# A change to a kernel

A Trainium2 kernel in raw Bass. Each change is traced through the code before it is run; then its result is given, and at the end why.

## The inputs

From the reference program:

~~~python
kernel_name = 'mk_conv_preact_d2_conv_nchw256_r2_5adcac'
_drawn_inputs = setup_inputs
def setup_inputs(seed: int=0):
    np.random.seed(seed)
    _w = jnp.asarray
    def _rec_inputs():
        import jax
        import jax.numpy as jnp
        _gk = jax.random.key(seed)
        x = -0.0003929 + 0.9999 * jax.random.normal(jax.random.fold_in(_gk, 1), (16, 128, 32, 32), jnp.float32)
        return x
    x = _rec_inputs()
    def _L0_conv_setup():
        import jax, jax.numpy as jnp
        import numpy as np
        from jax import lax
        BN_EPS = 1e-05
        key = jax.random.key(seed)
        ks = jax.random.split(key, 4)
        B, C1, H, W = (16, 128, 32, 32)
        E, C2, K = (4, 128, 3)
        x = jax.random.normal(ks[0], (B, C1, H, W), dtype=jnp.float32)
        w_route = jax.random.normal(ks[1], (E, C1), dtype=jnp.float32) * 0.02
        b_route = jnp.zeros((E,), dtype=jnp.float32)
        w_experts = jax.random.normal(ks[2], (E, C2, C1, K, K), dtype=jnp.float32) * 0.02
        bn_gamma = jnp.ones((C2,), dtype=jnp.float32)
        bn_beta = jnp.zeros((C2,), dtype=jnp.float32)
        bn_mean = jnp.zeros((C2,), dtype=jnp.float32)
        bn_var = jnp.ones((C2,), dtype=jnp.float32)
        return {'x': x, 'w_route': w_route, 'b_route': b_route, 'w_experts': w_experts, 'bn_gamma': bn_gamma, 'bn_beta': bn_beta, 'bn_mean': bn_mean, 'bn_var': bn_var}
    _L0_conv_all = _L0_conv_setup()
    _L0_conv_in = {k: v for k, v in _L0_conv_all.items() if k in ('w_route', 'b_route', 'w_experts', 'bn_gamma', 'bn_beta', 'bn_mean', 'bn_var')}
    del _L0_conv_all
    def _L1_conv_setup():
        import jax, jax.numpy as jnp
        import numpy as np
        key = jax.random.key(seed)
        kx, kw = jax.random.split(key)
        x = jax.random.normal(kx, (32, 128, 56, 56), dtype=jnp.float32)
        W = jax.random.normal(kw, (128, 128, 3, 3), dtype=jnp.float32)
        return {'x': x, 'W': W}
    _L1_conv_all = _L1_conv_setup()
    _L1_conv_in = {k: v for k, v in _L1_conv_all.items() if k in ('W',)}
    del _L1_conv_all
    return {'x': x, 'L0_conv_w_route': _L0_conv_in['w_route'], 'L0_conv_b_route': _L0_conv_in['b_route'], 'L0_conv_w_experts': _L0_conv_in['w_experts'], 'L0_conv_bn_gamma': _L0_conv_in['bn_gamma'], 'L0_conv_bn_beta': _L0_conv_in['bn_beta'], 'L0_conv_bn_mean': _L0_conv_in['bn_mean'], 'L0_conv_bn_var': _L0_conv_in['bn_var'], 'L1_conv_W': _L1_conv_in['W']}
def setup_inputs(seed=0):
    import zlib
    import numpy as np
    out = dict(_drawn_inputs(seed))
    spreads = {'L0_conv_b_route': (0.0, 0.381),
     'L0_conv_bn_gamma': (1.0, 0.2),
     'L0_conv_bn_beta': (0.0, 0.1),
     'L0_conv_bn_mean': (0.0, 0.1),
     'L0_conv_bn_var': (1.0, 0.2)}
    factors = {'L0_conv_w_route': 52.774}
    for name, (base, spread) in spreads.items():
        noise = np.random.default_rng([zlib.crc32(name.encode()), seed]).standard_normal(out[name].shape)
        drawn = base * np.exp(spread * noise) if base else spread * noise
        out[name] = jnp.asarray(drawn.astype(out[name].dtype))
    for name, factor in factors.items():
        out[name] = (out[name] * factor).astype(out[name].dtype)
    return out
~~~

## The kernel

This version passes the check below. Parts that the changes do not touch are left out, as marked.

~~~python
from contextlib import ExitStack
import numpy as np
import concourse.bass as bass
from concourse import mybir
F32 = mybir.dt.float32
F16 = mybir.dt.float16
I32 = mybir.dt.int32
ALU = mybir.AluOpType
ACT = mybir.ActivationFunctionType
B, C, H, W = 16, 128, 32, 32
E, K = 4, 3
HW = H * W
GSIZE = 4
PH = H + 2
KCO = K * C
BANK = 512
GN_EPS = 1e-5
BN_EPS = 1e-5
ACT_SCALE = 256.0
ROOT_HW = 32.0
TILES, TROWS = H // 4, 4
# ... lines 22 to 27 left out
DIRECT_PARTS = ((G1, (1,)), (G1, (0, 2)), (G0, (0, 1, 2)), (G2, (0, 1, 2)))
TAP_ORDER = (4, 3, 5, 1, 0, 2, 7, 6, 8)
MID, IN = 0, 1
LAG = 3
CHAINS = B + LAG
# ... lines 33 to 39 stand in the diff
    out_v = out.rearrange("b c h w -> b c (h w)")
    we_v = w_experts.rearrange("p k e x o -> p k e (x o)")
    x_quarters = x.rearrange("b c (s h) w -> b s c (h w)", s=QUARTERS)
    ws_v = w_sign.rearrange("p y x o -> p (y x o)")
    with ExitStack() as ctx:
        def sb(name, shape, dt=F32):
            return ctx.enter_context(nc.sbuf_tensor(name, shape, dt))
        def psum(name, shape):
            return ctx.enter_context(nc.psum_tensor(name, shape, F32))
        def sem(name):
            return ctx.enter_context(nc.semaphore(name))
        X = sb("X", [C, B * HW])
        we = sb("we", [C, E, K, KCO])
        U = [sb(f"U{p}", [C, K, KCO]) for p in range(RING)]
        UM = [sb(f"UM{p}", [C, 4, KCO]) for p in range(2)]
        even = sb("even", [C, 2, KCO])
        xn = [sb(f"xn{p}", [C, PH, W]) for p in range(RING)]
        e_rows = sb("e_rows", [C, TILES, TROWS, W])
# ... lines 58 to 80 left out
        bn_full = sb("bn_full", [C, 1])
        bn_mscale = sb("bn_mscale", [C, 1])
        bn_shift = sb("bn_shift", [C, 1])
        bn_direct = sb("bn_direct", [C, 1])
# ... lines 85 to 92 stand in the diff
        var = sb("var", [C, CHAINS, 2])
        dev = sb("dev", [C, B])
        dev2 = sb("dev2", [C, CHAINS, 2])
        spread = sb("spread", [C, CHAINS, 2])
        ve = sb("ve", [C, CHAINS, 2])
        rstd = sb("rstd", [C, CHAINS, 2])
        nbias = sb("nbias", [C, CHAINS, 2])
        ysum = sb("ysum", [C, B])
        zr = sb("zr", [C, B])
        pooled = sb("pooled", [C, B, E])
        th = sb("th", [C, B, E])
        route = sb("route", [C, B, E])
        pb = psum("pb", [C, TILES, 2, W])
        pa = psum("pa", [C, TILES, 2, W])
# ... lines 107 to 109 left out
        ps = psum("ps", [C, BANK])
# ... lines 111 to 115 left out
        zeroed = sem("zeroed")
# ... lines 117 to 122 left out
        route_prm_ready = sem("route_prm_ready")
        ws_ready = sem("ws_ready")
        parts_ready = sem("parts_ready")
        agg_ready = sem("agg_ready")
        nm_in_ready = sem("nm_in_ready")
        nm_mid_ready = sem("nm_mid_ready")
        var_in_ready = sem("var_in_ready")
        var_mid_ready = sem("var_mid_ready")
        gnm_ready = sem("gnm_ready")
        dev_ready = sem("dev_ready")
        dev2_ready = sem("dev2_ready")
        spread_ready = sem("spread_ready")
        gvar_ready = sem("gvar_ready")
        ve_ready = sem("ve_ready")
        rstd_ready = sem("rstd_ready")
        nbias_mid_ready = sem("nbias_mid_ready")
        nbias_in_ready = sem("nbias_in_ready")
        zr_ready = sem("zr_ready")
        pooled_ready = sem("pooled_ready")
# ... lines 142 to 148 stand in the diff
        kernel_ready = sem("kernel_ready")
        e_ready = sem("e_ready")
        f_ready = sem("f_ready")
        v_ready = sem("v_ready")
        direct_ready = sem("direct_ready")
        m_ready = sem("m_ready")
        minus_ready = sem("minus_ready")
        sums_ready = sem("sums_ready")
        outer_ready = sem("outer_ready")
# ... lines 158 to 163 stand in the diff
        lo_ready = sem("lo_ready")
        conv_ready = sem("conv_ready")
        evacuated = sem("evacuated")
        h_stored = [sem(f"h_stored{i}") for i in range(B - LATE)]
        out_added = [sem("out_added0"), sem("out_added1")]
# ... lines 169 to 175 stand in the diff
            n = HW // QUARTERS
            return img(0)[:, q * n:(q + 1) * n]
        def flat(ap):
            return ap.rearrange("p a b -> p (a b)")
        def flat3(ap):
            return ap.rearrange("p t k w -> p (t k w)")
        def wait(eng, s, n):
            if n > 0:
                eng.wait_ge(s, n)
# ... lines 185 to 190 left out
        def kernel_part(u, part):
            g, taps = DIRECT_PARTS[part]
            row = u[:, g, :].rearrange("p (k n) -> p k n", k=K)
            return row[:, taps[0]:taps[-1] + 1:max(taps[-1] - taps[0], 2) if len(taps) == 2 else 1, :]
        def direct_bank(i):
            return (pc, pd)[i + 2 - ND]
        def cols(c):
            return (IN if c < LAG else MID), (2 if c < B else 1)
        def small_bank(c):
            return pc[:, c - 1, :] if c in (1, 2) else ps[:]
        def gnm(c, a, b):
            return small_bank(c)[:, 2 * c + a:2 * c + b]
        def gvar(c, a, b):
            return small_bank(c)[:, 64 + 2 * c + a:64 + 2 * c + b]
        def logits(c):
            return small_bank(c)[:, 128 + E * c:128 + E * (c + 1)]
        def dma_added_before(i):
            return sum(1 for j in range(i % 2, i, 2) if j not in DVE_RESIDUAL)
        def h_before(i):
            return sum(1 for j in DVE_RESIDUAL if j < i)
        def wait_h(eng, i):
            if i == B - 1:
                eng.wait_ge(h_ready, h_before(i) + 2)
            elif i in DVE_RESIDUAL:
                eng.wait_ge(h_ready, h_before(i) + 1)
            else:
# ... lines 217 to 222 stand in the diff
            if i == B - 1:
                return ((BANK, BANK + BANK // 2), (0, BANK), (BANK + BANK // 2, HW))
            return ((0, BANK), (BANK, HW))
        def conv_psum(first, last):
            bank = first // BANK
            if last - first < BANK and last == HW:
# ... lines 229 to 234 left out
        def _(sp):
            def load(i):
                sp.dma_start(img(i), x_v[i, :, :]).then_inc(x_loaded[i], 16)
            def load_row(slot, row):
                sp.dma_start(we[:, :, slot, :], we_v[:, row, :, :]).then_inc(we_loaded[slot], 16)
# ... lines 240 to 265 left out
        def _(pool):
# ... lines 267 to 271 left out
            def residual(i):
                pool.wait_ge(silu_ready, silus(i))
                g.dma_start(img(i), flat3(y[i % 2][:]), accum_op=ALU.add).then_inc(added[i % 2], 16)
# ... lines 275 to 300 left out
        def _(pe):
            mm_ = nc.tensor.matmul
            def warm(products):
                for n in range(products):
                    mm_(pd[:, 0, 0:C], ones[:], ones[:], start=True, stop=True)
            def group_means(c):
                a, b = cols(c)
                if b > IN:
                    pe.wait_ge(nm_in_ready, c + 1)
                if a == MID:
                    pe.wait_ge(nm_mid_ready, c - LAG + 1)
                if c > 2:
                    wait(pe, nbias_mid_ready, c - LAG)
                    pe.wait_ge(nbias_in_ready, min(c, B))
                    pe.wait_ge(dev_ready, min(c, B))
                    pe.wait_ge(th_ready, min(c, B))
                mm_(gnm(c, a, b), gsum[:], nm[:, c, a:b], start=True, stop=True).then_inc(gnm_ready, 1)
            def group_vars(c):
                a, b = cols(c)
                pe.wait_ge(spread_ready, columns_to(c))
                mm_(gvar(c, a, b), gmat[:], spread[:, c, a:b], start=True, stop=True).then_inc(gvar_ready, 1)
            def route_logits(i):
                pe.wait_ge(pooled_ready, i + 1)
                mm_(logits(i), ones[:], pooled[:, i, :], start=True, stop=True).then_inc(logits_ready, 1)
            def direct_part(i, part, half):
# ... lines 326 to 332 stand in the diff
                for kx in taps:
                    c0, c1 = reach(kx, 0, W, W)
                    mm = mm_(rows[:, r0 - half * (H // 2):r1 - half * (H // 2), c0:c1],
                             U[i % RING][:, slot, kx * C:(kx + 1) * C],
                             xn[i % RING][:, r0 + ky:r1 + ky, c0 + kx - 1:c1 + kx - 1],
                             start=(part == 0), stop=(last and kx == taps[-1]))
# ... lines 339 to 346 left out
            def minus_points(t):
                r = rank(t)
                pe.wait_ge(v_ready, 5 * r + 2)
                wait(pe, minus_ready, r)
# ... lines 351 to 362 left out
            def end_points(t):
                r = rank(t)
                pe.wait_ge(v_ready, 5 * r + 5)
                wait(pe, y_ready, 4 * r)
# ... lines 367 to 369 left out
            def product(i, part, tap, first, last):
                ky, kx = tap // K, tap % K
                r0, r1 = reach(ky, first // W, last // W, H)
                c0, c1 = reach(kx, 0, W, W)
                rows = conv_psum(first, last).rearrange("p (h w) -> p h w", w=W)
                mm = mm_(rows[:, r0 - first // W:r1 - first // W, c0:c1], ws[:, tap * C:(tap + 1) * C],
                         (hi, lo)[part][i % 2][:, r0 + ky - 1:r1 + ky - 1, c0 + kx - 1:c1 + kx - 1],
# ... lines 377 to 398 stand in the diff
                    if part == 0 and (first, last) == three:
                        pe.wait_ge(sums_ready, 2 * (B - ND))
                    for tap in TAP_ORDER:
                        product(i, part, tap, first, last)
            pe.wait_ge(zeroed, 2)
# ... lines 404 to 416 stand in the diff
            direct_part(0, 2, 0)
            group_means(2)
            direct_part(0, 2, 1)
            group_vars(2)
# ... lines 421 to 423 left out
            for t in range(1, B + 1):
                c = t + LAG - 1
                if t < B:
# ... lines 427 to 432 left out
                    if t == 1:
                        group_vars(c)
                    end_points(t)
                if t == 1:
# ... lines 437 to 454 stand in the diff
            activation = nc.scalar.activation
            def mean_in(i):
                act.wait_ge(x_loaded[i], 16)
                wait(act, nm_in_ready, i)
                activation(junk["mean"][:], img(i), ACT.Identity, scale=-1.0 / (HW * ROOT_HW),
                           accum_out=nm[:, i, IN:IN + 1]).then_inc(nm_in_ready, 1)
            def var_in(i):
                act.wait_ge(nm_in_ready, i + 1)
                wait(act, var_in_ready, i)
                activation(junk["var"][:], img(i), ACT.Square, bias=nm[:, i, IN:IN + 1], scale=1.0 / ROOT_HW,
                           accum_out=var[:, i, IN:IN + 1]).then_inc(var_in_ready, 1)
            def mean_mid(i):
                c = i + LAG
                act.wait_ge(silu_ready, silus(i))
                activation(nm[:, c, MID:MID + 1], ysum[:, i:i + 1], ACT.Identity, bias=nm[:, i, IN:IN + 1],
                           scale=-1.0 / (HW * ROOT_HW)).then_inc(nm_mid_ready, 1)
            def var_mid(i):
                c = i + LAG
                wait_h(act, i)
                act.wait_ge(nm_mid_ready, i + 1)
# ... lines 475 to 499 stand in the diff
                activation(ve[:, c, a:b], gvar(c, a, b), ACT.Identity, bias=epsilon[:, 0:1],
                           scale=1.0 / ACT_SCALE ** 2).then_inc(ve_ready, 1)
            def bias(c, k):
                act.wait_ge(rstd_ready, c + 1)
                activation(nbias[:, c, k:k + 1], gnm(c, k, k + 1), ACT.Copy,
# ... lines 505 to 510 stand in the diff
                if i - RING >= ND:
                    act.wait_ge(v_ready, 5 * (rank(i - RING) + 1))
                elif i - RING >= 0:
                    act.wait_ge(direct_ready, 2 * (i - RING + 1))
                normalise_rows(i, 0, H)
            def normalise_rows(i, first, last):
                act.wait_ge(nbias_in_ready, i + 1)
                activation(xn[i % RING][:, 1 + first:1 + last, :],
                           img(i).rearrange("p (h w) -> p h w", h=H)[:, first:last, :], ACT.Identity,
                           bias=nbias[:, i, IN:IN + 1], scale=rstd[:, i, IN:IN + 1]).then_inc(xn_ready, 1)
            def routing(i):
                act.wait_ge(logits_ready, i + 1)
                activation(th[:, i, :], logits(i), ACT.Tanh, scale=0.5).then_inc(th_ready, 1)
                act.wait_ge(th_ready, i + 1)
                activation(route[:, i, :], th[:, i, :], ACT.Copy, bias=0.5, scale=0.5).then_inc(route_ready, 1)
            def mix(i):
                act.wait_ge(route_ready, i + 1)
                if i - RING >= ND:
                    act.wait_ge(m_ready, 3 * (rank(i - RING) + 1))
                elif i - RING >= 0:
                    act.wait_ge(direct_ready, 2 * (i - RING + 1))
                for g in range(K):
                    act.wait_ge(we_loaded[g], 16)
                activation(flat(U[i % RING][:]), flat(we[:, 0, :, :]), ACT.Copy,
                           scale=route[:, i, 0:1]).then_inc(mix_first, 1)
            def mix_first_part(i, part):
                act.wait_ge(route_ready, i + 1)
                act.wait_ge(we_loaded[DIRECT_PARTS[part][0]], 16)
                activation(kernel_part(U[i % RING], part), kernel_part(we[:, 0, :, :], part), ACT.Copy,
                           scale=route[:, i, 0:1]).then_inc(mix_first, 1)
            def sign_weights():
                act.wait_ge(ws_loaded, 16)
                activation(ws[:], ws_raw[:], ACT.Sign).then_inc(ws_ready, 1)
            def copy_minus(t):
                r = rank(t)
                act.wait_ge(m_ready, 3 * r + 1)
                wait(act, sums_ready, 2 * r)
                activation(minus[:], flat3(pb[:]), ACT.Copy).then_inc(minus_ready, 1)
            def silu(i):
                if i == 0:
                    act.wait_ge(bn_ready, 5)
                if i < ND:
                    act.wait_ge(direct_ready, 2 * (i + 1))
                    activation(flat3(y[i % 2][:]), flat(direct_bank(i)[:]), ACT.Silu, bias=bn_shift[:, 0:1],
                               scale=bn_direct[:, 0:1], accum_out=ysum[:, i:i + 1]).then_inc(silu_ready, 1)
                elif i < B - 1:
                    act.wait_ge(y_ready, 4 * (rank(i) + 1))
                    activation(flat3(y[i % 2][:]), flat3(y[i % 2][:]), ACT.Silu, bias=bn_shift[:, 0:1],
                               scale=bn_tiles[:, 0:1], accum_out=ysum[:, i:i + 1]).then_inc(silu_ready, 1)
                else:
# ... lines 561 to 574 stand in the diff
            def split_hn(i):
                c = i + LAG
                wait(act, lo_ready, i)
                activation(hn[:], img(i), ACT.Identity, bias=nbias[:, c, MID:MID + 1],
                           scale=rstd[:, c, MID:MID + 1]).then_inc(hn_ready, 1)
            def evacuate(i):
# ... lines 581 to 583 left out
                activation(ev[i % 2][:], flat(pc[:]), ACT.Copy, scale=1.0 / ACT_SCALE).then_inc(evacuated, 1)
            for q in (1, 3):
                act.dma_start(quarter(q), x_quarters[0, q, :, :]).then_inc(x_quarter_loaded[q], 16)
            act.wait_ge(zeroed, 1)
            activation(warm_out[:], nhalf[:, 0:1], ACT.Silu)
            act.wait_ge(zeroed, 3 + RING)
# ... lines 590 to 608 stand in the diff
            var_in(2)
# ... lines 610 to 615 stand in the diff
            routing(2)
# ... lines 617 to 632 stand in the diff
                    evacuate(t - 2)
                bias(c, MID)
                split_hi(t - 1)
                if c < B:
                    bias(c, IN)
# ... lines 638 to 645 left out
                    mean_in(c + 1)
                if c < B:
                    routing(c)
# ... lines 649 to 655 stand in the diff
            split_hn(B - 1)
        @block.vector
        def _(dve):
            v = nc.vector
            def group_matrix():
# ... lines 661 to 664 left out
                v.scalar_tensor_tensor(out=gsum[:], in0=gdist[:], scalar=0.0, in1=gge[:], op0=ALU.is_le,
                                       op1=ALU.mult).then_inc(gmat_ready, 1)
                dve.wait_ge(gmat_ready, 1)
                v.tensor_scalar(gmat[:], gsum[:], 1.0 / ROOT_HW, None, ALU.mult).then_inc(gmat_ready, 1)
            def parameters():
                dve.wait_ge(prm_loaded, 16)
                v.tensor_scalar(bn_ve[:], prm[:, P_VAR:P_VAR + 1], BN_EPS, None, ALU.add).then_inc(bn_ve_ready, 1)
                v.tensor_scalar(bshare[:], prm[:, P_BROUTE:P_BROUTE + E], 1.0 / C, None, ALU.mult) \
# ... lines 673 to 713 stand in the diff
                if e == 1:
                    dve.wait_ge(mix_first, firsts_before(i) + 1)
                else:
                    dve.wait_ge(mixed, mixes_before(i) + e - 1)
                v.scalar_tensor_tensor(out=flat(U[i % RING][:]), in0=flat(we[:, e, :, :]), scalar=route[:, i, e:e + 1],
                                       in1=flat(U[i % RING][:]), op0=ALU.mult, op1=ALU.add).then_inc(mixed, 1)
            def even_rows(i):
# ... lines 721 to 723 left out
                dve.wait_ge(mixed, mixes_before(i + 1))
                v.tensor_tensor(even[:, 0, :], u[:, G0, :], u[:, G2, :], ALU.add).then_inc(even_ready, 1)
                v.scalar_tensor_tensor(out=even[:, 1, :], in0=u[:, G2, :], scalar=4.0, in1=u[:, G0, :],
                                       op0=ALU.mult, op1=ALU.add).then_inc(even_ready, 1)
            def kernel_rows(i, sign):
                if i < ND or i >= B:
                    return
                u, um, r = U[i % RING], UM[i % 2], rank(i)
                first = M1 if sign < 0 else P1
                dve.wait_ge(even_ready, 2 * r + 1)
                v.tensor_tensor(um[:, first, :], even[:, 0, :], u[:, G1, :], ALU.subtract if sign < 0 else ALU.add) \
                 .then_inc(kernel_ready, 1)
# ... lines 736 to 749 stand in the diff
                if i < ND or i >= B:
                    return
                r, vi = rank(i), V[i % 2]
                dve.wait_ge(e_ready, r + 1)
                v.tensor_tensor(vi[:, :, M1, :], e_rows[:, :, 2, :], e_rows[:, :, 1, :], ALU.subtract) \
                 .then_inc(v_ready, 1)
                dve.wait_ge(f_ready, r + 1)
                v.scalar_tensor_tensor(out=vi[:, :, M2, :], in0=f_rows[:, :, 0, :], scalar=-2.0,
                                       in1=f_rows[:, :, 1, :], op0=ALU.mult, op1=ALU.add).then_inc(v_ready, 1)
                v.tensor_tensor(vi[:, :, P1, :], e_rows[:, :, 2, :], e_rows[:, :, 1, :], ALU.add) \
                 .then_inc(v_ready, 1)
                v.scalar_tensor_tensor(out=vi[:, :, P2, :], in0=f_rows[:, :, 0, :], scalar=2.0,
                                       in1=f_rows[:, :, 1, :], op0=ALU.mult, op1=ALU.add).then_inc(v_ready, 1)
# ... lines 763 to 771 left out
            def inverse_inner(t):
# ... lines 773 to 784 left out
                v.scalar_tensor_tensor(out=yt[:, :, 1, :], in0=diffs[:, :, 1, :], scalar=-0.5, in1=diffs[:, :, 0, :],
                                       op0=ALU.mult, op1=ALU.add).then_inc(y_ready, 1)
                v.tensor_tensor(yt[:, :, 2, :], sums[:, :, 0, :], sums[:, :, 1, :], ALU.subtract).then_inc(y_ready, 1)
            def inverse_outer(t):
# ... lines 789 to 791 left out
                for a, b in ((0, TILES // 2), (TILES // 2, TILES)) if t == B - 1 else ((0, TILES),):
                    for k, row, scale in ((0, 0, K_ZERO), (1, 3, K_INF)):
                        v.scalar_tensor_tensor(out=yt[:, a:b, row, :], in0=pe_[:, a:b, k, :], scalar=scale,
                                               in1=outer[:, a:b, k, :], op0=ALU.mult, op1=ALU.add) \
                         .then_inc(y_ready, 1)
            def residual(i):
                dve.wait_ge(silu_ready, silus(i))
                v.tensor_tensor(img(i), flat3(y[i % 2][:]), img(i), ALU.add).then_inc(h_ready, 1)
# ... lines 800 to 816 stand in the diff
            def output_part(i, n):
                first, last = out_parts(i)[n]
                dve.wait_ge(conv_ready, 2 * i + 1 + n)
                part = img(i)[:, first:last]
                v.scalar_tensor_tensor(out=part, in0=conv_psum(first, last), scalar=1.0 / ACT_SCALE, in1=part,
                                       op0=ALU.mult, op1=ALU.add).then_inc(out_ready, 1)
            group_matrix()
# ... lines 824 to 866 stand in the diff
                mix(t + 1, 3)
                even_rows(t + 1)
                kernel_rows(t + 1, -1)
# ... lines 870 to 895 left out
~~~

## The check

Each version is built for the chip and then run in the instruction-level simulator with its race detector on. The run must end, and the outputs must be finite and agree with the reference within bounds. A version can fail by a data race, a semaphore race, a deadlock, NaN or inf, wrong values, a read of memory that it has not written, or a refusal by the build. The simulator fills memory that was never written with NaN and refuses most reads of bytes that still belong to an earlier tile.

## Change 1, to the kernel above

~~~diff
--- before.py
+++ after.py
@@ -33,7 +33,7 @@
 LATE = 2
 RING = 3
 QUARTERS = 4
-WARM = (7, 3)
+WARM = (9, 2, 4, 8)
 P_GAMMA, P_BETA, P_MEAN, P_VAR, P_WROUTE, P_BROUTE, P_COLS = 0, 1, 2, 3, 4, 8, 12
 def build(nc, x, w_experts, w_sign, params, out):
     x_v = x.rearrange("b c h w -> b c (h w)")
@@ -85,8 +85,13 @@
         bn_tiles = sb("bn_tiles", [C, 1])
         bshare = sb("bshare", [C, E])
         wroute = sb("wroute", [C, E])
-        parts = {i: sb(f"parts{i}", [C, n, 6]) for i, n in ((0, QUARTERS), (1, 2), (B - 1, 2))}
-        agg = {i: sb(f"agg{i}", [C, 2]) for i in (0, 1, B - 1)}
+        parts = {i: sb(f"parts{i}", [C, n, 6]) for i, n in ((0, QUARTERS), (1, 2))}
+        agg = {i: sb(f"agg{i}", [C, 2]) for i in (0, 1)}
+        first_dev = sb("first_dev", [C, E])
+        last_nm = sb("last_nm", [C, 1])
+        last_ysum = sb("last_ysum", [C, 1])
+        last_var = sb("last_var", [C, 1])
+        last_spread = sb("last_spread", [C, 1])
         junk = {n: sb(f"junk_{n}", [C, HW]) for n in ("mean", "var", "mid")}
         warm_out = sb("warm_out", [C, 1])
         nm = sb("nm", [C, CHAINS, 2])
@@ -142,7 +147,9 @@
         logits_ready = sem("logits_ready")
         th_ready = sem("th_ready")
         route_ready = sem("route_ready")
+        first_dev_ready = sem("first_dev_ready")
         xn_ready = sem("xn_ready")
+        xn_low_ready = sem("xn_low_ready")
         mix_first = sem("mix_first")
         mixed = sem("mixed")
         even_ready = sem("even_ready")
@@ -158,6 +165,8 @@
         y_ready = sem("y_ready")
         silu_ready = sem("silu_ready")
         added = [sem("added0"), sem("added1")]
+        last_nm_ready = sem("last_nm_ready")
+        last_spread_ready = sem("last_spread_ready")
         h_ready = sem("h_ready")
         hi_ready = sem("hi_ready")
         hn_ready = sem("hn_ready")
@@ -169,7 +178,7 @@
         out_ready = sem("out_ready")
         stored = sem("stored")
         ND = 1
-        DVE_RESIDUAL = (0, B - 2, B - 1)
+        DVE_RESIDUAL = (0, B - 1)
         def img(i):
             return X[:, i * HW:(i + 1) * HW]
         def quarter(q):
@@ -217,6 +226,8 @@
                 eng.wait_ge(added[i % 2], 16 * (dma_added_before(i) + 1))
         def silus(i):
             return i + 1 + (i == B - 1)
+        def his(i):
+            return i + 2 + (i == B - 1)
         def columns_to(c):
             return sum(cols(k)[1] - cols(k)[0] for k in range(c + 1))
         def out_parts(i):
@@ -326,7 +337,9 @@
                 slot, taps = DIRECT_PARTS[part]
                 ky = {G0: 0, G1: 1, G2: 2}[slot]
                 last = part == len(DIRECT_PARTS) - 1
-                pe.wait_ge(xn_ready, 1 if i == part == half == 0 else i + 2)
+                pe.wait_ge(xn_ready, i + 1)
+                if i == 0 and half == 1:
+                    pe.wait_ge(xn_low_ready, 1)
                 pe.wait_ge(mixed, mixes_before(i) + (E - 1) * (part + 1))
                 r0, r1 = reach(ky, half * (H // 2), (half + 1) * (H // 2), H)
                 rows = direct_bank(i)[:, half, :].rearrange("p (h w) -> p h w", w=W)
@@ -377,22 +390,24 @@
                          start=(part == 0 and tap == TAP_ORDER[0]), stop=(part == 1 and tap == TAP_ORDER[-1]))
                 if part == 1 and tap == TAP_ORDER[-1]:
                     mm.then_inc(conv_ready, 1)
-            def sign_half(i, part, half):
-                if half == 0:
-                    pe.wait_ge((hi_ready, lo_ready)[part], i + 1)
-                    if part == 0:
+            def sign_half(i, part, half, taps=TAP_ORDER):
+                if part == 0:
+                    pe.wait_ge(hi_ready, 1 if i == half == 0 else his(i))
+                    if half == 0:
                         wait(pe, evacuated, min(i, B - LATE))
-                for tap in TAP_ORDER:
+                else:
+                    pe.wait_ge(lo_ready, i + 1)
+                for tap in taps:
                     product(i, part, tap, half * BANK, (half + 1) * BANK)
             def sign_conv_last():
                 i = B - 1
                 one, two, three = out_parts(i)
                 for part, (first, last) in ((0, two), (0, one), (1, one), (1, two), (0, three), (1, three)):
                     if part == 0 and (first, last) == two:
-                        pe.wait_ge(hi_ready, B)
+                        pe.wait_ge(hi_ready, his(i) - 1)
                         pe.wait_ge(out_ready, 1)
                     if part == 0 and (first, last) == one:
-                        pe.wait_ge(hi_ready, B + 1)
+                        pe.wait_ge(hi_ready, his(i))
                         pe.wait_ge(out_ready, 2)
                     if part == 1 and (first, last) == one:
                         pe.wait_ge(lo_ready, B)
@@ -404,13 +419,15 @@
             warm(WARM[0])
             pe.wait_ge(gmat_ready, 2)
             group_means(0)
+            warm(WARM[1])
             group_vars(0)
+            warm(WARM[2])
+            group_means(1)
             route_logits(0)
-            group_means(1)
-            group_vars(1)
-            warm(WARM[1])
+            warm(WARM[3])
             direct_part(0, 0, 0)
             direct_part(0, 0, 1)
+            group_vars(1)
             direct_part(0, 1, 0)
             route_logits(1)
             direct_part(0, 1, 1)
@@ -437,18 +454,22 @@
                     pe.wait_ge(ws_ready, 1)
                 if t == B:
                     sign_conv_last()
+                elif t == B - 1:
+                    sign_half(t - 1, 0, 0)
+                    sign_half(t - 1, 0, 1, TAP_ORDER[:5])
+                    group_means(c + 1)
+                    sign_half(t - 1, 0, 1, TAP_ORDER[5:])
+                    sign_half(t - 1, 1, 0, TAP_ORDER[:5])
+                    group_vars(c + 1)
+                    sign_half(t - 1, 1, 0, TAP_ORDER[5:])
+                    sign_half(t - 1, 1, 1)
                 else:
                     sign_half(t - 1, 0, 0)
                     sign_half(t - 1, 0, 1)
                     if c < B:
                         route_logits(c)
-                    if t == B - 1:
-                        group_means(c + 1)
                     sign_half(t - 1, 1, 0)
-                    if t < B - 1:
-                        group_means(c + 1)
-                    else:
-                        group_vars(c + 1)
+                    group_means(c + 1)
                     sign_half(t - 1, 1, 1)
         @block.scalar
         def _(act):
@@ -475,25 +496,62 @@
                 wait(act, var_mid_ready, i)
                 activation(junk["mid"][:], img(i), ACT.Square, bias=nm[:, c, MID:MID + 1], scale=1.0 / ROOT_HW,
                            accum_out=var[:, c, MID:MID + 1]).then_inc(var_mid_ready, 1)
-            def deviations(c):
+            def last_mean():
+                i, c = B - 1, CHAINS - 1
+                act.wait_ge(silu_ready, silus(i) - 1)
+                activation(last_nm[:], ysum[:, i:i + 1], ACT.Identity, bias=nm[:, i, IN:IN + 1],
+                           scale=-1.0 / (HW * ROOT_HW)).then_inc(last_nm_ready, 1)
+                act.wait_ge(silu_ready, silus(i))
+                act.wait_ge(last_nm_ready, 1)
+                activation(nm[:, c, MID:MID + 1], last_ysum[:], ACT.Identity, bias=last_nm[:, 0:1],
+                           scale=-1.0 / (HW * ROOT_HW)).then_inc(nm_mid_ready, 1)
+            def last_variance():
+                i, c = B - 1, CHAINS - 1
+                act.wait_ge(nm_mid_ready, i + 1)
+                for half in range(2):
+                    act.wait_ge(h_ready, h_before(i) + half + 1)
+                    wait(act, var_mid_ready, i + half)
+                    activation(junk["mid"][:, 0:BANK], img(i)[:, half * BANK:(half + 1) * BANK], ACT.Square,
+                               bias=nm[:, c, MID:MID + 1], scale=1.0 / ROOT_HW,
+                               accum_out=(var[:, c, MID:MID + 1], last_var[:])[half]).then_inc(var_mid_ready, 1)
+                    if half == 0:
+                        squares(c)
+                        act.wait_ge(dev2_ready, columns_to(c))
+                        act.wait_ge(var_mid_ready, i + 1)
+                        activation(last_spread[:], dev2[:, c, MID:MID + 1], ACT.Identity, bias=var[:, c, MID:MID + 1],
+                                   scale=float(HW)).then_inc(last_spread_ready, 1)
+                act.wait_ge(last_spread_ready, 1)
+                act.wait_ge(var_mid_ready, i + 2)
+                activation(spread[:, c, MID:MID + 1], last_spread[:], ACT.Identity,
+                           bias=last_var[:, 0:1]).then_inc(spread_ready, 1)
+            def squares(c):
                 a, b = cols(c)
                 act.wait_ge(gnm_ready, c + 1)
                 if b > IN:
                     act.wait_ge(nm_in_ready, c + 1)
-                    act.wait_ge(var_in_ready, c + 1)
                 if a == MID:
                     act.wait_ge(nm_mid_ready, c - LAG + 1)
-                    act.wait_ge(var_mid_ready, c - LAG + 1)
                 for k in range(a, b):
                     activation(dev2[:, c, k:k + 1], gnm(c, k, k + 1), ACT.Square, bias=nm[:, c, k:k + 1],
                                scale=-1.0 / ROOT_HW).then_inc(dev2_ready, 1)
-                if b > IN:
+            def add_variance(c, k):
+                a, b = cols(c)
+                act.wait_ge(dev2_ready, columns_to(c) - (b - 1 - k))
+                if k == IN:
+                    act.wait_ge(var_in_ready, c + 1)
+                else:
+                    act.wait_ge(var_mid_ready, c - LAG + 1)
+                activation(spread[:, c, k:k + 1], dev2[:, c, k:k + 1], ACT.Identity, bias=var[:, c, k:k + 1],
+                           scale=float(HW)).then_inc(spread_ready, 1)
+            def deviation(c):
+                if c < B:
                     activation(dev[:, c:c + 1], gnm(c, IN, IN + 1), ACT.Identity, bias=nm[:, c, IN:IN + 1],
                                scale=-1.0 / ROOT_HW).then_inc(dev_ready, 1)
-                for k in range(a, b):
-                    act.wait_ge(dev2_ready, columns_to(c) - (b - 1 - k))
-                    activation(spread[:, c, k:k + 1], dev2[:, c, k:k + 1], ACT.Identity, bias=var[:, c, k:k + 1],
-                               scale=float(HW)).then_inc(spread_ready, 1)
+            def deviations(c):
+                squares(c)
+                deviation(c)
+                for k in range(*cols(c)):
+                    add_variance(c, k)
             def variance(c):
                 a, b = cols(c)
                 act.wait_ge(gvar_ready, c + 1)
@@ -505,6 +563,7 @@
                            scale=rstd[:, c, k:k + 1]).then_inc((nbias_mid_ready, nbias_in_ready)[k], 1)
             def pooled_plane(i):
                 act.wait_ge(dev_ready, i + 1)
+                act.wait_ge(rstd_ready, i + 1)
                 activation(zr[:, i:i + 1], dev[:, i:i + 1], ACT.Copy, scale=rstd[:, i, IN:IN + 1]) \
                     .then_inc(zr_ready, 1)
             def normalise(i):
@@ -561,14 +620,14 @@
                     for half in range(2):
                         act.wait_ge(y_ready, 4 * rank(i) + 4 + 2 * half)
                         part = flat3(y[i % 2][:, half * (TILES // 2):(half + 1) * (TILES // 2), :, :])
-                        activation(part, part, ACT.Silu, bias=bn_shift[:, 0:1], scale=bn_tiles[:, 0:1]) \
-                            .then_inc(silu_ready, 1)
+                        activation(part, part, ACT.Silu, bias=bn_shift[:, 0:1], scale=bn_tiles[:, 0:1],
+                                   accum_out=(ysum[:, i:i + 1], last_ysum[:])[half]).then_inc(silu_ready, 1)
             def split_hi(i):
                 c = i + LAG
                 act.wait_ge(nbias_mid_ready, i + 1)
                 if i >= 2:
                     act.wait_ge(conv_ready, 2 * (i - 1))
-                for first, last in ((0, H // 2 + 1), (H // 2 + 1, H)) if i == B - 1 else ((0, H),):
+                for first, last in ((0, H // 2 + 1), (H // 2 + 1, H)) if i in (0, B - 1) else ((0, H),):
                     activation(hi[i % 2][:, first:last, :], img(i).rearrange("p (h w) -> p h w", h=H)[:, first:last, :],
                                ACT.Identity, bias=nbias[:, c, MID:MID + 1], scale=rstd[:, c, MID:MID + 1]) \
                         .then_inc(hi_ready, 1)
@@ -590,19 +649,17 @@
             deviations(0)
             variance(0)
             bias(0, IN)
-            pooled_plane(0)
             normalise_rows(0, 0, H // 2 + 1)
             routing(0)
             mix_first_part(0, 0)
+            mix_first_part(0, 1)
             deviations(1)
-            mix_first_part(0, 1)
-            normalise_rows(0, H // 2 + 1, H)
+            mix_first_part(0, 2)
             variance(1)
-            mix_first_part(0, 2)
             bias(1, IN)
             pooled_plane(1)
+            mix_first_part(0, 3)
             normalise(1)
-            mix_first_part(0, 3)
             routing(1)
             mix(1)
             mean_in(2)
@@ -610,6 +667,7 @@
             deviations(2)
             mean_in(3)
             variance(2)
+            var_in(3)
             bias(2, IN)
             pooled_plane(2)
             normalise(2)
@@ -617,16 +675,18 @@
             mix(2)
             silu(0)
             mean_mid(0)
-            var_in(3)
+            squares(LAG)
+            deviation(LAG)
+            add_variance(LAG, IN)
+            sign_weights()
+            var_mid(0)
+            add_variance(LAG, MID)
+            copy_minus(1)
             for t in range(1, B):
                 c = t + LAG - 1
-                if t == 1:
-                    copy_minus(t)
-                var_mid(t - 1)
-                deviations(c)
-                if t == 1:
-                    sign_weights()
-                else:
+                if t > 1:
+                    var_mid(t - 1)
+                    deviations(c)
                     copy_minus(t)
                 variance(c)
                 if t >= 2:
@@ -649,7 +709,8 @@
                     mix(c)
                 if c + 1 < B:
                     var_in(c + 1)
-            deviations(CHAINS - 1)
+            last_mean()
+            last_variance()
             variance(CHAINS - 1)
             bias(CHAINS - 1, MID)
             split_hi(B - 1)
@@ -673,41 +734,59 @@
                  .then_inc(route_prm_ready, 1)
                 v.tensor_scalar(wroute[:], prm[:, P_WROUTE:P_WROUTE + E], -ROOT_HW / ACT_SCALE, None, ALU.mult) \
                  .then_inc(route_prm_ready, 1)
-            def batch_norm():
+            def bn_factor():
                 dve.wait_ge(bn_rs_ready, 1)
                 v.tensor_tensor(bn_full[:], bn_rs[:], prm[:, P_GAMMA:P_GAMMA + 1], ALU.mult).then_inc(bn_ready, 1)
+            def bn_scales():
                 dve.wait_ge(bn_ready, 1)
                 v.tensor_tensor(bn_mscale[:], bn_full[:], prm[:, P_MEAN:P_MEAN + 1], ALU.mult).then_inc(bn_ready, 1)
                 v.tensor_scalar(bn_direct[:], bn_full[:], 1.0 / ACT_SCALE, None, ALU.mult).then_inc(bn_ready, 1)
                 v.tensor_scalar(bn_tiles[:], bn_full[:], INVERSE_SCALE / ACT_SCALE, None, ALU.mult) \
                  .then_inc(bn_ready, 1)
+            def bn_offset():
                 dve.wait_ge(bn_ready, 2)
                 v.tensor_tensor(bn_shift[:], prm[:, P_BETA:P_BETA + 1], bn_mscale[:], ALU.subtract) \
                  .then_inc(bn_ready, 1)
             def part_stats(i, n):
                 size = HW // parts[i].shape[1]
                 v.bn_stats(parts[i][:, n, :], img(i)[:, n * size:(n + 1) * size]).then_inc(parts_ready, 1)
-            def aggregate(i, c, k, nm_ready, var_ready):
-                dve.wait_ge(parts_ready, {0: QUARTERS, 1: QUARTERS + 2, B - 1: QUARTERS + 4}[i])
+            def aggregate(i):
+                dve.wait_ge(parts_ready, QUARTERS + 2 * i)
                 v.bn_aggr(agg[i][:], parts[i][:]).then_inc(agg_ready, 1)
-                dve.wait_ge(agg_ready, 1 + (0, 1, B - 1).index(i))
-                v.tensor_scalar(nm[:, c, k:k + 1], agg[i][:, 0:1], -1.0 / ROOT_HW, None, ALU.mult) \
-                 .then_inc(nm_ready, 1)
-                v.tensor_scalar(var[:, c, k:k + 1], agg[i][:, 1:2], 1.0, None, ALU.mult).then_inc(var_ready, 1)
+                dve.wait_ge(agg_ready, i + 1)
+                v.tensor_scalar(nm[:, i, IN:IN + 1], agg[i][:, 0:1], -1.0 / ROOT_HW, None, ALU.mult) \
+                 .then_inc(nm_in_ready, 1)
+                v.tensor_scalar(var[:, i, IN:IN + 1], agg[i][:, 1:2], 1.0, None, ALU.mult).then_inc(var_in_ready, 1)
+            def first_routes():
+                dve.wait_ge(dev_ready, 1)
+                dve.wait_ge(route_prm_ready, 2)
+                v.tensor_scalar(first_dev[:], wroute[:], dev[:, 0:1], None, ALU.mult).then_inc(first_dev_ready, 1)
+            def first_pooled():
+                dve.wait_ge(first_dev_ready, 1)
+                dve.wait_ge(rstd_ready, 1)
+                v.scalar_tensor_tensor(out=pooled[:, 0, :], in0=first_dev[:], scalar=rstd[:, 0, IN:IN + 1],
+                                       in1=bshare[:], op0=ALU.mult, op1=ALU.add).then_inc(pooled_ready, 1)
+            def first_low_rows():
+                dve.wait_ge(nbias_in_ready, 1)
+                dve.wait_ge(zeroed, 3 + RING)
+                first = H // 2 + 1
+                v.tensor_scalar(xn[0][:, 1 + first:1 + H, :],
+                                img(0).rearrange("p (h w) -> p h w", h=H)[:, first:H, :], rstd[:, 0, IN:IN + 1],
+                                nbias[:, 0, IN:IN + 1], ALU.mult, ALU.add).then_inc(xn_low_ready, 1)
             def pool_routes(c):
                 if c < B:
-                    dve.wait_ge(zr_ready, c + 1)
+                    dve.wait_ge(zr_ready, c)
                     v.scalar_tensor_tensor(out=pooled[:, c, :], in0=wroute[:], scalar=zr[:, c:c + 1], in1=bshare[:],
                                            op0=ALU.mult, op1=ALU.add).then_inc(pooled_ready, 1)
-            def mix_part(i, part):
-                n = len(DIRECT_PARTS) * i + part
-                dve.wait_ge(mix_first, n + 1)
-                for e in range(1, E):
-                    if e > 1:
-                        dve.wait_ge(mixed, (E - 1) * n + e - 1)
-                    u = kernel_part(U[i % RING], part)
-                    v.scalar_tensor_tensor(out=u, in0=kernel_part(we[:, e, :, :], part), scalar=route[:, i, e:e + 1],
-                                           in1=u, op0=ALU.mult, op1=ALU.add).then_inc(mixed, 1)
+            def mix_part(part, e):
+                n = (E - 1) * part + e - 1
+                if e == 1:
+                    dve.wait_ge(mix_first, part + 1)
+                else:
+                    dve.wait_ge(mixed, n)
+                u = kernel_part(U[0], part)
+                v.scalar_tensor_tensor(out=u, in0=kernel_part(we[:, e, :, :], part), scalar=route[:, 0, e:e + 1],
+                                       in1=u, op0=ALU.mult, op1=ALU.add).then_inc(mixed, 1)
             def mix(i, e):
                 if i < ND or i >= B:
                     return
@@ -736,14 +815,17 @@
                 dve.wait_ge(even_ready, 2 * r + 2)
                 v.scalar_tensor_tensor(out=um[:, first + 1, :], in0=u[:, G1, :], scalar=2.0 * sign,
                                        in1=even[:, 1, :], op0=ALU.mult, op1=ALU.add).then_inc(kernel_ready, 1)
-            def transform_sums(i):
+            def all_rows(i):
+                if i < ND or i >= B:
+                    return
+                dve.wait_ge(xn_ready, i + 1)
+                v.scalar_tensor_tensor(out=flat3(e_rows[:]), in0=flat(xn[i % RING][:, 0:H, :]), scalar=-4.0,
+                                       in1=flat(xn[i % RING][:, 2:2 + H, :]), op0=ALU.mult, op1=ALU.add) \
+                 .then_inc(e_ready, 1)
+            def inner_rows(i):
                 if i < ND or i >= B:
                     return
                 rows = lambda first: xn[i % RING][:, first:first + H, :].rearrange("p (t k) w -> p t (k w)", k=TROWS)
-                dve.wait_ge(xn_ready, i + 2)
-                v.scalar_tensor_tensor(out=flat3(e_rows[:]), in0=flat(xn[i % RING][:, 0:H, :]), scalar=-4.0,
-                                       in1=flat(xn[i % RING][:, 2:2 + H, :]), op0=ALU.mult, op1=ALU.add) \
-                 .then_inc(e_ready, 1)
                 v.tensor_tensor(f_rows[:].rearrange("p t k w -> p t (k w)"), rows(2)[:, :, W:3 * W],
                                 rows(0)[:, :, W:3 * W], ALU.subtract).then_inc(f_ready, 1)
             def transform(i):
@@ -800,17 +882,13 @@
             def residual_last():
                 i = B - 1
                 for half in range(2):
-                    dve.wait_ge(silu_ready, i + 1 + half)
+                    dve.wait_ge(silu_ready, silus(i) - 1 + half)
                     part = img(i)[:, half * BANK:(half + 1) * BANK]
                     rows = flat3(y[i % 2][:, half * (TILES // 2):(half + 1) * (TILES // 2), :, :])
                     v.tensor_tensor(part, rows, part, ALU.add).then_inc(h_ready, 1)
-                for half in range(2):
-                    dve.wait_ge(h_ready, h_before(i) + half + 1)
-                    part_stats(i, half)
-                aggregate(i, CHAINS - 1, MID, nm_mid_ready, var_mid_ready)
             def low_part(i):
                 dve.wait_ge(hn_ready, i + 1)
-                dve.wait_ge(hi_ready, i + 1 + (i == B - 1))
+                dve.wait_ge(hi_ready, his(i))
                 if i >= 2:
                     dve.wait_ge(conv_ready, 2 * (i - 1))
                 v.tensor_tensor(flat(lo[i % 2][:]), hn[:], flat(hi[i % 2][:]), ALU.subtract).then_inc(lo_ready, 1)
@@ -824,43 +902,51 @@
             for q in range(QUARTERS):
                 dve.wait_ge(x_quarter_loaded[q], 16)
                 part_stats(0, q)
-            aggregate(0, 0, IN, nm_in_ready, var_in_ready)
+            aggregate(0)
             parameters()
-            dve.wait_ge(route_prm_ready, 2)
             dve.wait_ge(x_loaded[1], 16)
             part_stats(1, 0)
-            pool_routes(0)
+            first_routes()
             part_stats(1, 1)
-            aggregate(1, 1, IN, nm_in_ready, var_in_ready)
-            mix_part(0, 0)
+            aggregate(1)
+            first_pooled()
+            first_low_rows()
             mix_part(0, 1)
-            batch_norm()
             mix_part(0, 2)
+            mix_part(0, 3)
+            mix_part(1, 1)
+            mix_part(1, 2)
+            mix_part(1, 3)
+            mix_part(2, 1)
+            bn_factor()
+            mix_part(2, 2)
+            bn_scales()
+            mix_part(2, 3)
+            bn_offset()
             pool_routes(1)
-            mix_part(0, 3)
-            transform_sums(1)
+            mix_part(3, 1)
+            mix_part(3, 2)
+            mix_part(3, 3)
+            all_rows(1)
+            inner_rows(1)
             transform(1)
             mix(1, 1)
             mix(1, 2)
+            pool_routes(2)
             mix(1, 3)
-            pool_routes(2)
             even_rows(1)
             kernel_rows(1, -1)
             kernel_rows(1, 1)
             for t in range(1, B):
-                transform_sums(t + 1)
+                all_rows(t + 1)
                 if t == 1:
                     residual(0)
+                inner_rows(t + 1)
                 transform(t + 1)
-                if t > 1:
-                    mix(t + 1, 1)
-                if t - 1 in DVE_RESIDUAL and t - 1 >= ND:
-                    residual(t - 1)
+                mix(t + 1, 1)
                 inverse_sums(t)
                 inverse_inner(t)
                 inverse_outer(t)
-                if t == 1:
-                    mix(t + 1, 1)
                 low_part(t - 1)
                 mix(t + 1, 2)
                 pool_routes(t + LAG - 1)
~~~

### Trace

1. Hunks in order.
- `WARM`: four counts.
- Buffers: `parts`, `agg` lose B-1; new `first_dev`, `last_nm`, `last_ysum`, `last_var`, `last_spread`.
- Semaphores: new `first_dev_ready`, `xn_low_ready`, `last_nm_ready`, `last_spread_ready`.
- `DVE_RESIDUAL` = (0, 15): image 14 takes the DMA residual.
- `his(i)`: new `hi_ready` count.
- `direct_part`: `xn_ready` i+1, `xn_low_ready` for half 1.
- `sign_half`, `sign_conv_last`: `hi_ready` waits, `taps`.
- PE prologue reordered; t = 15 split around `group_means(17)`, `group_vars(17)`.
- ACT: `last_mean`, `last_variance`, `deviations` split; `rstd_ready` wait in `pooled_plane`; `accum_out` in the last `silu`; `split_hi(0)` in two.
- ACT program: `pooled_plane(0)` and the second `normalise_rows` leave; chain 3 unrolled.
- DVE: `batch_norm` split, `first_routes`, `first_pooled`, `first_low_rows`, `zr_ready` c, `mix_part(part, e)`, `all_rows`/`inner_rows`, reduced `residual_last`, new order.

2. Semaphore budget. The printed lines name about 55 plus the per-image lists; four more stay below the 256 on the core, of which some are reserved. The new SBUF buffers hold below 40 bytes a partition.

3. `hi_ready`. `split_hi(0)` adds 2, images 1 to 14 add 1, image 15 adds 2: after image i the value is i+2, after 15 it is 18. `his(0)`=2, `his(7)`=9, `his(15)`=18. `sign_half(0,0,0)` waits 1: output rows 0..15 need `hi` rows 0..16, written by `(0, H // 2 + 1)`. Half 1 waits 2. `sign_conv_last` part `two` = (0, 512) waits 17, the first piece of image 15. The counts agree.

4. `xn_ready`. ACT now adds one per image, value i+1, which `all_rows` and `direct_part` wait for. Half 0 reads padded rows 1..17, and ACT writes `1 + first:1 + last` = 1..17. DVE writes 18..32 after `nbias_in_ready` 1, which follows `rstd_ready` 1 through `bias`. `direct_part(0,0,1)` waits `xn_low_ready`; its ky=1 rows 17..32 include ACT's row 17, closed by `xn_ready` 1. Reuse: `normalise(3)` waits `direct_ready` 2, behind the matmuls that waited on `xn_low_ready`. Two fp32 pointer scalars share a dtype, as the Trainium skill, "DVE: scalar operands, raw-bit mode, write accounting and state across instructions", requires.

5. Routing of image 0. Old value: `wroute*(dev*rstd)+bshare`; new: `(wroute*dev)*rstd+bshare`, equal up to rounding. `zr_ready` starts at image 1, so after `pooled_plane(c)` it is c, matching `dve.wait_ge(zr_ready, c)`. The removed `route_prm_ready` 2 wait reappears in `first_routes`, ahead of every reader of `bshare`. `pooled_ready` keeps the order 0, 1, 2 on DVE.

6. Prologue cycle? DVE `first_routes` needs `dev_ready` 1: `aggregate(0)`, `group_means(0)`, `deviations(0)`. `first_pooled` needs `rstd_ready` 1, from `variance(0)` and a producer in lines left out. PE `group_means(1)` needs `aggregate(1)`, issued before `first_pooled`. `group_vars(1)` follows `direct_part(0,0,*)`, needing `mixed` 3 from `mix_first_part(0,0)`; `variance(1)` waits on it, and `mix_first_part(0,3)` comes later. `direct_part(0,1,0)` needs `mixed` 6, from part 1, issued before `deviations(1)`. `pool_routes(1)` needs `pooled_plane(1)`, ahead of `route_logits(1)`. `pool_routes(2)` needs `bias(2)`, hence `group_vars(2)` after `direct_part(0,2,1)` with `mixed` 9; `mix(1,1)` needs ACT `mix(1)`, earlier. No cycle forms.

7. PSUM banks in the prologue. Chain 0 sits in `ps`, chain 1 in `pc[:,0]`, chain 2 in `pc[:,1]`, the direct convolution in `direct_bank(0)` = `pd`. In `ps`: `group_vars(0)` waits `spread_ready` 1, whose activation follows the `dev` read on ACT; `route_logits(0)` waits `pooled_ready` 1, behind `rstd_ready` 1 and so `ve`. Does `bias(0, IN)` reading `gnm(0)` race with the `logits(0)` write? Formerly the chain ran `bias`, `pooled_plane(0)`, `zr_ready`, `pool_routes(0)`, `route_logits(0)`, so the read was ordered before the write.

8. The new chain. `route_logits(0)` has one wait: `pe.wait_ge(pooled_ready, i + 1)`. `first_pooled` waits `first_dev_ready` 1 and `rstd_ready` 1 only; `dve.wait_ge(nbias_in_ready, 1)` stands in `first_low_rows`, after it. Earlier PE waits: `group_means(1)` has c=1, so the `c > 2` block with `nbias_in_ready` is skipped and only `nm_in_ready` 2 remains, from `aggregate(1)` on DVE, whose last ACT knowledge is `dev_ready` 1. `bias(0, IN)` starts on `rstd_ready` 1 too. ACT reads `ps[:, 1:2]` while PE may write `ps[:, 128:132]`; `ps` is `[C, BANK]` fp32, one 2 KiB bank, all 128 partitions. The Trainium skill, "PSUM — Partial Sum Buffer", states that two engines on one bank and quadrant collide even at disjoint columns. Both branches hang from `rstd_ready` 1 and no printed wait joins them. The producer of `rstd` is left out; it cannot follow `bias(0, IN)`, which waits on it.

9. Does chain 1 keep the ordering? `pooled_plane(1)` follows `bias(1, IN)` on ACT, and `zr_ready` 1 gates `pool_routes(1)` and `route_logits(1)`. The link lost in step 8 is specific to image 0.

10. Chain 3. `squares(3)` waits `gnm_ready` 4; columns MID then IN bring `dev2_ready` to 4, 5. `add_variance(3, IN)` waits 5, `MID` waits 4; `spread_ready` reaches `columns_to(3)`=5 after both. `var_in(3)` moved earlier keeps its `nm_in_ready` 4 wait. `var_mid(0)` waits `h_ready` 1; `residual(0)` follows `all_rows(2)`, needing `normalise(2)`, issued earlier.

11. Image 14 by DMA. `dma_added_before(14)` counts 2..12 = 6, so the wait is `added0` 112. `h_before(15)`=1, `h_ready` runs 2, 3, as `last_variance` waits. The pool's loop over images is left out.

12. Last chain. `silus(15)`=17. `last_nm` = nm_in − ysum0·s, then `nm[:,18,MID]` subtracts `last_ysum`·s: the full negative mean. `nm_mid_ready` reaches 16, `var_mid_ready` 16 then 17; the `junk["mid"]` rewrite waits 15 and 16. `spread` = HW·dev2 + var0 + var1, with scale 1/32 squared giving 1/1024. `last_var` is written at half 1 before the wait on 17. The calls for t = 15, 16 in lines 638 to 645 and 870 to 895 are left out.

13. t = 15 on PE. `TAP_ORDER[:5]` and `[5:]` keep `start` on tap 4 and `stop` on tap 8; the inserted products write `ps`, not the `pc` banks, so the open group keeps its bits. `group_means(17)` needs `nm_mid_ready` 15, from `silu(14)`, independent of these taps.

14. Weighing. Counts and values close. The open item is step 8: the ACT read of `gnm(0)` in `bias(0, IN)` and the PE write of `logits(0)` share bank `ps` with no order on any schedule, and it is met in the prologue. The forecast is a PSUM bank conflict reported as a data race; a pass remains possible if the detector judges by bytes.

Verdict before the run: it fails with a data race (chance of passing: 30 in 100).

### Result

The version failed with a data race.

~~~text
PsumBankConflict: PSUM bank conflict (core 0): PE WRITE(ps) and the earlier Activation READ(ps) both use PSUM bank 7, partitions 0-31, and nothing orders them: the earlier instruction is Activation instruction #8 and engine PE is only synchronized with Activation instructions through #7.
Prior Instruction I-1607 : ACT Activation wait:S[rstd_ready]>=1 out=[dt.float32@nbias_set+1:[[38, 128], [1, 1]]] in=[dt.float32@ps_set+1:[[512, 128], [1, 1]], 0, dt.float32@rstd_set+1:[[38, 128], [1, 1]], 0] func=ActivationFunctionType.Copy  update:S[nbias_in_ready]++1
Current Instruction I-273 :  PE Matmult wait:S[pooled_ready]>=1 out=[dt.float32@ps_set+128:[[512, 128], [1, 4]]] in=[dt.float32@pooled_set:[[64, 128], [1, 4]], dt.float32@ones_set:[[128, 128], [1, 128]]] start_tensor_calc=True stop_tensor_calc=True tile_size=(128, 128) tile_position=(0, 0)  update:S[logits_ready]++1
~~~

## Trying a fix

Step 8 found this fault: Activation instruction #8, I-1607, is `bias(0, IN)` reading `ps` column 1, and I-273 is `route_logits(0)` writing column 128, gated only by `pooled_ready`. The PE needs `nbias_in_ready` 1 before that write; waiting there leaves `first_pooled` independent of `bias`.

~~~diff
--- before.py
+++ after.py
@@ -333,4 +333,5 @@
             def route_logits(i):
                 pe.wait_ge(pooled_ready, i + 1)
+                pe.wait_ge(nbias_in_ready, i + 1)
                 mm_(logits(i), ones[:], pooled[:, i, :], start=True, stop=True).then_inc(logits_ready, 1)
             def direct_part(i, part, half):
~~~

`bias(0, IN)` raises `nbias_in_ready` to 1 when its read of `ps` is complete, so the logits write comes after it. It needs only `rstd_ready` 1 and stands ahead of `routing(0)`, so no cycle forms. For later images `pooled_plane(i)` already follows `bias(i, IN)`, and the count i + 1 never exceeds 16. The remaining risk is a fault this one hid, in the reordered last chain or the left-out loops; a pass is more likely than not. Chance of passing: 77 in 100.

The patched version passed the check.

The run confirms that this read and write of `ps` are now ordered, though the patched version was not run on a chip. It cures the fault and gives up the freedom of the image 0 logits write to overlap `bias(0, IN)`. For images 1 and 2 the wait repeats an order that the printed lines give; for later ones the forecast's `pooled_plane(i)` rests on left-out lines. `first_pooled` could have carried the wait instead.

## Why change 1 failed

The rule that decides comes from the Trainium skill, "PSUM — Partial Sum Buffer": two engines that access one bank and quadrant at the same time collide, even at disjoint columns.

Before the change, `pooled_plane(0)` stood behind `bias(0, IN)` in the ACT queue, and its `zr_ready` carried that order on to PE. On a chip the two accesses would collide if they overlapped in time, with `nbias` for image 0 at risk; this is not run on a chip.

The trace in hindsight. Step 8 decided it, by naming the pair of accesses that the check then reported. Steps 1 and 13 misname a chain: at t = 15, `c = t + LAG - 1` is 17, so `group_means(c + 1)` and `group_vars(c + 1)` are those of chain 18, and `group_means(18)` waits `nm_mid_ready` 16, from `last_mean` after both halves of `silu(15)`, not 15 from `silu(14)`. That error does not bear on the verdict. The result settles the doubt in step 14: for two engines' accesses to PSUM, the detector judges by bank and quadrant, not by bytes. Steps 6, 7 and 8 rested on the left-out producer of `rstd`, step 11 on the left-out pool loop, step 12 on left-out tail calls, and step 13's naming of the `pc` banks on the left-out part of `conv_psum`. The patched version adds one wait and passes the simulator, so those places held there. The trace named no second fault.

To carry over. When a change shortens a semaphore chain by moving a step to another engine, list the PSUM reads and writes that the removed step stood behind in its queue, and check that each is still ordered with the accesses of other engines to the same bank and quadrant, whatever the columns.
